# A change to a kernel

A Trainium2 kernel in raw Bass. Each change is traced through the code before it is run; then its result is given, and at the end why.

## The inputs

The reference program's inputs, by name, type and shape:

~~~text
x: float32 [12500, 256]
src: int32 [200000]
dst: int32 [200000]
L0_gnn_eps: float32 [1]
L0_gnn_W1: float32 [256, 512]
L0_gnn_b1: float32 [512]
L0_gnn_W2: float32 [512, 256]
L0_gnn_b2: float32 [256]
L0_gnn_gamma: float32 [256]
L0_gnn_beta: float32 [256]
L0_ffn_gate_w: float32 [256, 8]
L0_ffn_gate_b: float32 [8]
L0_ffn_w1: float32 [8, 256, 1024]
L0_ffn_b1: float32 [8, 1024]
L0_ffn_w2: float32 [8, 1024, 256]
L0_ffn_b2: float32 [8, 256]
~~~

## The kernel

This version passes the check below. Parts that the changes do not touch are left out, as marked.

~~~python
import math
from contextlib import ExitStack
from dataclasses import dataclass
import numpy as np
import concourse.bass as bass
from concourse import mybir
ALU = mybir.AluOpType
ACT = mybir.ActivationFunctionType
AX = mybir.AxisListType
RMAX = bass.bass_isa.ReduceOp.max
F32 = mybir.dt.float32
F16 = mybir.dt.float16
I32 = mybir.dt.int32
P = 128
N = 12500
D = 256
NE = 200000
NX = 8
F = 1024
CAP = -(-5 * N // (4 * NX))
# ... lines 21 to 24 left out
QT = 4
QN = QT * P
NQ = -(-N // QN)
NB = NQ * QT
# ... lines 29 to 37 left out
FIRST = tuple(sum(sum(tiles) for tiles in UNIT_TILES[:u]) for u in range(NU + 1))
HT = FIRST[NU]
# ... lines 40 to 49 left out
NG = -(-(ET - HT) // GT)
# ... lines 51 to 60 left out
SLOTS = QN * -(-CAP // QN)
SG = SLOTS // QN
ROW = D + 12
R5 = 5
# ... lines 65 to 67 left out
assert NQ % R5 == 0 and D == 2 * P and PAD_DST >= N
assert EP % PT == 0 and HT % PT == 0 and HI * P >= N and KEY <= 2 * D
MIX = 4
PIECES = 2
TILES, MIXED = {}, {}
# ... lines 73 to 85 left out
ORDER = sorted(AT, key=lambda q: AT[q]) + [NQ - 1]
assert sorted(ORDER) == list(range(NQ)) and PIECES * RG * MIX * XK == HI - HI % XK
# ... lines 88 to 98 left out
def walk(engine, stages, count, ring):
    def step(s):
        for stage, lag in stages:
            if 0 <= s - lag < count:
                stage(s - lag, (s - lag) % ring, (s - lag) // ring)
    for s in range(ring):
        step(s)
    with engine.Fori(1, count // ring - 1) as it:
        for j in range(ring):
            for stage, lag in stages:
                stage(it * ring + j - lag, (j - lag) % ring, it if j >= lag else it - 1)
    for s in range(count - ring, count + max(lag for _, lag in stages)):
        step(s)
def wait_count(engine, sem, value, register, step=1):
    if isinstance(value, int):
        engine.wait_ge(sem, value)
    else:
        engine.wait_ge(sem, register)
        engine.reg_add(register, register, step)
def counter(engine, name, start):
    register = engine.alloc_register(name)
    engine.reg_mov(register, start)
    return register
def at(q, n=1):
    return bass.ds(q * n, n)
def kernel_program(nc, x, src, dst, src_tail, dst_tail, eps, W1, b1, W2, b2, gamma, beta, gate_w, gate_b,
                   w1, xb1, w2, xb2, out):
    table = nc.dram_tensor("table", (P, NB, 2 * D), F16, kind="Internal").ap()
    rows_of = nc.dram_tensor("rows_of", (P, EP), I32, kind="Internal").ap()
    targets = nc.dram_tensor("targets", (P, EP), I32, kind="Internal").ap()
    buf = nc.dram_tensor("slot_rows", (NX * SLOTS, ROW), F32, kind="Internal").ap()
    with ExitStack() as whole:
# ... lines 131 to 137 left out
        halves = Halves(keep("halves", [P, 4, 2, DK * F], F16), keep("b1_two", [P, 2, FC], F32),
                        keep("tile_words", [1, NX // 2], I32))
        with ExitStack() as gnn:
            def hold(name, shape, dt):
                return gnn.enter_context(nc.sbuf_tensor(name, shape, dt))
            nodes = hold("nodes", [P, NQ, QT * D], F32)
            stats = hold("stats", [P, DK, NQ * 6], F32)
            gam = hold("gam", [P, DK], F32)
            bet = hold("bet", [P, DK], F32)
            with ExitStack() as edges:
                def lend(name, shape, dt):
                    return edges.enter_context(nc.sbuf_tensor(name, shape, dt))
                words, cols = halves.lend(I32, NG), halves.lend(I32, HG)
                plan = Plan(
                    cold=lend("cold", [P, NG * GT], F32), key=lend("key", [P, HT], F32), low=lend("low", [P, HT], F32),
                    words=words, cols=cols,
                    unit=lend("unit", [P, NU], I32), least=lend("least", [P, NG], F32),
                    above=lend("above", [P, NG], F32), below=lend("below", [P, NG], F32),
                    upper=lend("upper", [P, NU], F32), lower=lend("lower", [P, NU], F32),
                    general=lend("general", [P, 1], I32), base=lend("base", [P, NB], F32),
# ... lines 158 to 163 left out
                with ExitStack() as signals:
                    norm = stage_norm(nc, signals, x, src, dst, src_tail, dst_tail, eps, b1, b2, gamma, beta, table,
# ... lines 166 to 168 left out
                    stage_edges(nc, norm, halves, table, rows_of, targets, buf, ident, nodes, plan, stats, w1f, w2f, W1, W2, W1s,
# ... lines 170 to 223 left out
def stage_norm(nc, signals, x, src, dst, src_tail, dst_tail, eps, b1, b2, gamma, beta, table, rows_of, targets,
               ident, epsc, nodes, plan, halves, w1f, w2f, W1s, W2s, b1s, b2s, gam, bet):
    with ExitStack() as ctx:
        def sb(name, shape, dt):
            return ctx.enter_context(nc.sbuf_tensor(name, shape, dt))
        def sem(name):
            return signals.enter_context(nc.semaphore(name))
        xin = flat32(plan.counts).bitcast(F32)[:, 0:R5 * QT * D].rearrange("p (r t d) -> p r t d", r=R5, t=QT)
        src_all = flat32(w1f).bitcast(I32)[:, 0:EP]
        dsti = flat32(w2f).bitcast(I32)[:, 0:EP]
        ranges_of = flat32(w1f).bitcast(I32)[:, EP:EP + NP]
# ... lines 235 to 240 left out
        row_no = halves.lend(I32, EP)
# ... lines 242 to 247 left out
        block = rest[:, HT:HT + 2 * NP].bitcast(I32).rearrange("p (a n) -> p a n", a=2)
        block8 = rest[:, HT + 2 * NP:HT + 2 * NP + 2 * NG].rearrange("p (a n) -> p a n", a=2)
        hot_min = flat32(W2s)[:, 0:HT]
        bound = flat32(W2s)[:, HT:HT + NG]
        gmin = flat32(W1s)[:, 0:HG]
        gmini = flat32(W1s).bitcast(I32)[:, HG:2 * HG]
        spans = flat32(W1s)[:, 2 * HG:2 * HG + NG]
        spani = flat32(W1s).bitcast(I32)[:, 2 * HG + NG:2 * HG + 2 * NG]
        blocki = flat32(W2s).bitcast(I32)[:, HT + NG:HT + 3 * NG].rearrange("p (a g) -> p a g", a=2)
# ... lines 257 to 264 left out
        turnf = sb("n_turnf", [P, NU], I32)
# ... lines 266 to 275 left out
        def norm_sync(sp):
            def load(q, j, rnd):
                if not (isinstance(rnd, int) and rnd == 0):
                    sp.wait_ge(s_xn, q - R5 + 1)
                if isinstance(q, int) and q == NQ - 1:
                    sp.dma_start(xin[:, j, 0, :], x[q * QN:q * QN + P, :]).then_inc(s_x[j], 16)
                    sp.dma_start(xin[0:N - q * QN - P, j, 1, :], x[q * QN + P:N, :]).then_inc(s_x[j], 16)
# ... lines 283 to 289 left out
            for q in range(2):
                load(q, q, 0)
# ... lines 292 to 296 left out
            for q in range(2, R5):
                load(q, q, 0)
            for it in range(1, NQ // R5 - 1):
                for j in range(R5):
                    store(it * R5 + j - R5, j, it - 1)
                    load(it * R5 + j, j, it)
# ... lines 303 to 306 left out
            for q in range(NQ - R5, NQ):
                store(q - R5, q % R5, q // R5 - 1)
                load(q, q % R5, q // R5)
            for q in range(NQ - R5, NQ):
                store(q, q % R5, q // R5)
            for j in range(R5):
                sp.wait_ge(s_tab[j], 16 * (NQ // R5))
            sp.wait_ge(s_kept, 32)
        def norm_gpsimd(pool):
# ... lines 316 to 320 left out
            for a, b, least in BOUNDS:
                nc.gpsimd.memset(bound[:, a:b], float(least)).then_inc(s_const, 1)
# ... lines 323 to 338 left out
        def norm_scalar(act):
# ... lines 340 to 358 left out
            normed = counter(act, "n_normed", R5)
            walk(act, [(std, 0), (parts, 1)], NQ, R5)
            act.wait_ge(s_w, 64)
        def norm_vector(dve):
# ... lines 363 to 365 left out
            stat_seen = counter(dve, "n_stat_seen", R5 + 1)
# ... lines 367 to 374 left out
            def stat(q, j, rnd):
                if isinstance(q, int) and q == NQ - 1:
# ... lines 377 to 386 left out
            def norm(q, j, rnd):
# ... lines 388 to 398 left out
            def extremes():
# ... lines 400 to 402 left out
                for tiles, a, b in ((ends[:, hot_to], 0, HT // PT), (plan.cold[:, :], HT // PT, NP)):
                    by_four = tiles.rearrange("p (g t) -> p g t", t=PT)
# ... lines 405 to 409 left out
                dve.sem_inc(s_ends, 1)
            def sources():
# ... lines 412 to 419 left out
                dve.sem_inc(s_rows, 1)
                then(nc.vector.scalar_tensor_tensor(out=kone, in0=high, scalar=float(TW), in1=ends[:, hot_to],
                                                    op0=ALU.mult, op1=ALU.add))
            def windows():
# ... lines 424 to 446 left out
                then(nc.vector.tensor_tensor(wrong[3], block8[:, 0, :], bound, ALU.add))
# ... lines 448 to 493 left out
            def columns():
# ... lines 495 to 509 left out
            walk(dve, [(stat, 0), (norm, 1), (low, 2), (ranges, 0)], NQ, R5)
            windows()
            words()
            columns()
            dve.wait_ge(s_rng, link[0])
            dve.sem_inc(s_plan, 1)
        return Norm(norm_sync, norm_gpsimd, norm_scalar, norm_vector, s_tab, s_kept, s_lo, s_self, s_plan, s_id)
def stage_edges(nc, norm, halves, table, rows_of, targets, buf, ident, nodes, plan, stats, w1f, w2f, W1, W2, W1s, W2s, b1s,
                b2s):
    with ExitStack() as ctx:
        def sb(name, shape, dt):
            return ctx.enter_context(nc.sbuf_tensor(name, shape, dt))
        def psum(name, shape, dt):
            return ctx.enter_context(nc.psum_tensor(name, shape, dt))
        def sem(name):
            return ctx.enter_context(nc.semaphore(name))
        OR = 6
        BANKS = 4
        LAST = P * -(-(N - (NQ - 1) * QN) // P)
# ... lines 529 to 534 left out
        ranges_of = flat32(w1f).bitcast(I32)[:, EP:EP + NP]
        counts = plan.counts
        got = halves.lend(F16, RG, GT, 2 * D)
        idx = halves.lend(I32, RG, GT)
# ... lines 539 to 545 left out
        some = sb("e_some", [P, 2, PT], I32)
# ... lines 547 to 549 left out
        product = tally[:, BANKS - 1, :]
# ... lines 551 to 571 left out
        def ring_at(shift):
            return bass.ds(nc.s_assert_within(shift, 0, P - 1, skip_runtime_bounds_check_because="a remainder"), P)
# ... lines 574 to 579 left out
        def tiles_at(n, r):
            tiles = TILES.get(n, ())
            parts = (0, 0, 1, 2) if n in SPREAD or n == 0 else (0, 1, 2, 3)
            return tiles[len(tiles) * parts[r] // parts[RG]:len(tiles) * parts[r + 1] // parts[RG]]
# ... lines 584 to 594 left out
        with nc.Block() as block:
            @block.sync
            def _(sp):
                norm.sync(sp)
                def indices(n, r):
                    first = n * (RG * GT) + (HT + r * GT)
                    sp.dma_start(idx[:, r, :], rows_of[:, bass.ds(first, GT)]).then_inc(s_idx[r], 16)
                for r in range(RG):
                    indices(0, r)
                sp.wait_ge(norm.s_plan, 1)
# ... lines 605 to 630 left out
            def _(pool):
                norm.gpsimd(pool)
                pool.wait_ge(norm.s_kept, 32)
                nc.gpsimd.memset(zero[:, :], 0.0).then_inc(s_zero, 1)
                def gather(r):
                    for t in range(GT):
                        pool.indirect_dma_start(
                            got[:, r, t, :], None, table.rearrange("p h d -> (p h) d"),
                            bass.IndirectOffsetOnAxis(ap=idx[:, r, t:t + 1], axis=0)).then_inc(s_got[r], 16)
# ... lines 640 to 642 left out
                pinned = counter(pool, "pinned", 32)
                pool.wait_ge(norm.s_plan, 1)
                with pool.If(general_rounds(pool) > 0):
                    with pool.Fori(0, general_rounds(pool)):
                        pool.wait_ge(s_pin, pinned)
                        pool.reg_add(pinned, pinned, 32)
                        for t in range(PT):
                            pool.indirect_dma_start(
                                some_rows[:, t, :], None, table.rearrange("p h d -> (p h) d"),
                                bass.IndirectOffsetOnAxis(ap=some[:, 0, t:t + 1], axis=0)).then_inc(s_pgot, 16)
                    pool.wait_ge(s_zero, 1)
                done = counter(pool, "done", 2)
                free = counter(pool, "free", 1)
                have = counter(pool, "have", 32)
                with pool.Fori(0, SINGLE // RG):
                    for r in range(RG):
                        pool.wait_ge(s_idx[r], have)
                        pool.wait_ge(s_sum, done)
                        pool.reg_add(done, done, 1)
                        gather(r)
                    pool.reg_add(have, have, 16)
                with pool.Fori(0, NG // RG - SINGLE // RG - 1):
                    for r in range(RG):
                        pool.wait_ge(s_idx[r], have)
                        pool.wait_ge(s_free, free)
                        pool.reg_add(free, free, 1)
                        gather(r)
                    pool.reg_add(have, have, 16)
# ... lines 671 to 675 left out
            def _(pe):
                turn = counter(pe, "turn", 1)
                pe.sem_inc(s_pfree, 1)
                pe.wait_ge(s_init, 1)
                pe.wait_ge(norm.s_plan, 1)
                pe.wait_ge(norm.s_id, 2)
                with pe.If(general_rounds(pe) > 0):
                    with pe.Fori(0, general_rounds(pe)) as g:
                        first, end_ = block_range(pe, pe.value_load(ranges_of[0:1, at(g)], min_val=0, max_val=1 << 14))
                        pe.wait_ge(s_pgot, g * (16 * PT) + 16 * PT)
                        with pe.Fori(first, end_):
                            pe.wait_ge(s_phot, turn)
                            pe.wait_ge(s_padd, turn)
                            pe.reg_add(turn, turn, 1)
# ... lines 690 to 695 left out
                        pe.wait_ge(s_psum, pe.snap(pe.snap(turn) - 1))
                        pe.sem_inc(s_pfree, 1)
                    pe.reg_mov(turn, 1)
                pe.sem_inc(s_tile, OR)
                pe.sem_inc(s_used, 2)
# ... lines 701 to 712 left out
                def gathered(n, r):
# ... lines 714 to 716 left out
                    pe.reg_add(left, windows, 0)
                    with pe.Fori(0, left):
                        place = pe.snap(turn) % 2
                        pe.wait_ge(s_hot, turn)
                        pe.wait_ge(s_add, turn)
                        pe.reg_add(turn, turn, 1)
# ... lines 723 to 728 left out
                    pe.wait_ge(s_sum, turn)
                    pe.sem_inc(s_free, 1)
# ... lines 731 to 736 left out
                def piece(number):
# ... lines 738 to 741 left out
                    for k in range(width):
                        ins = nc.tensor.matmul(product, counts[:, k0 + k, 0:P], part[:, number % 2, k, :],
# ... lines 744 to 769 left out
                pe.reg_mov(turn, SINGLE + 1)
# ... lines 771 to 783 left out
                quad(NQ - 1, LAST)
            @block.scalar
            def _(act):
                norm.scalar(act)
                act.wait_ge(norm.s_lo, NQ)
                act.wait_ge(norm.s_self, 1)
# ... lines 790 to 813 left out
                act.wait_ge(norm.s_plan, 1)
# ... lines 815 to 823 left out
                quad(NQ - 1, LAST)
            @block.vector
            def _(dve):
                norm.vector(dve)
                turn = counter(dve, "turn", 1)
                last = counter(dve, "last", 0)
                nc.vector.memset(sums[:, :, :], 0.0).then_inc(s_init, 1)
                dve.wait_ge(s_init, 1)
                for q in range(OWN, NQ):
                    nc.vector.tensor_scalar(nodes[:, q, :], nodes[:, q, :], plan.selfs[:, 0:1], None,
                                            ALU.mult).then_inc(s_own2, 1)
                dve.wait_ge(norm.s_kept, 32)
                dve.wait_ge(s_own, OWN)
                dve.wait_ge(s_own2, NQ - OWN)
                def one_hot(rows, number, place, tiles, s_made):
                    nc.vector.tensor_scalar(rel[:, place, 0:tiles], rows, plan.base[:, block_no(number)], None,
                                            ALU.subtract).then_inc(s_made, 1)
                    dve.wait_ge(s_made, turn)
                    for t in range(tiles):
# ... lines 843 to 849 left out
                dve.sem_inc(s_padd, 1)
                with dve.If(general_rounds(dve) > 0):
                    with dve.Fori(0, general_rounds(dve)) as g:
# ... lines 853 to 856 left out
                        with dve.Fori(first, end_) as number:
                            one_hot(somef[:, :], dve.snap(number), 0, PT, s_prel).then_inc(s_phot, 1)
                            dve.wait_ge(s_psum, turn)
                            dve.wait_ge(s_padd, turn)
                            add_sums(0, dve.snap(number)).then_inc(s_padd, 1)
                            dve.reg_add(turn, turn, 1)
                    dve.wait_ge(s_padd, turn)
                    nc.vector.memset(sums[:, 0, 0:D], 0.0).then_inc(s_cleared, 1)
                    dve.wait_ge(s_cleared, 1)
                    dve.reg_mov(turn, 1)
                dve.sem_inc(s_sum, 1)
                dve.sem_inc(s_add, 1)
                dve.reg_mov(turn, SINGLE + 1)
                last_group = counter(dve, "last_group", SINGLE - 1)
# ... lines 871 to 878 left out
                def gathered_once(number):
# ... lines 880 to 892 left out
                    dve.reg_mov(last, dve.snap(word % P))
                def gathered(n, r):
# ... lines 895 to 898 left out
                    with dve.Fori(0, windows) as window:
                        place = dve.snap(dve.snap(turn) % 2)
# ... lines 901 to 903 left out
                        dve.wait_ge(s_rel, turn)
# ... lines 905 to 908 left out
                        dve.wait_ge(s_sum, turn)
                        dve.wait_ge(s_add, turn)
                        add_window(dve.snap(1 - place), group_no(dve.snap(last_group))).then_inc(s_add, 1)
                        dve.reg_mov(last, dve.snap(block + window))
                        dve.reg_mov(last_group, group)
                        dve.reg_add(turn, turn, 1)
# ... lines 915 to 924 left out
                def count(group):
# ... lines 926 to 930 left out
                    place = counts[:, :, bass.ds(column, TW)]
# ... lines 932 to 948 left out
                def spread(u, turns):
                    first = dve.snap(dve.value_load(plan.unit[0:1, u:u + 1], min_val=0, max_val=N) // P)
# ... lines 951 to 970 left out
                for n in range(NIT):
                    if n in MIXED and MIXED[n][1] == 0:
                        fold(MIXED[n][0])
                    for r in range(RG):
# ... lines 975 to 980 left out
                        if n in SPREAD and r == 0:
                            spread(SPREAD[n], n * RG + 2 if n * RG < SINGLE else turn)
                        for q in quads_at(n, r):
                            quad(q, n * RG + r + 2 if n * RG < SINGLE else turn)
                dve.wait_ge(s_sum, turn)
                dve.wait_ge(s_add, turn)
                then(add_window(dve.snap(dve.snap(dve.snap(turn) + 1) % 2), group_no(dve.snap(last_group))))
                quad(NQ - 1, turn)
                measure(NQ - 1, N - (NQ - 1) * QN)
@dataclass
class Route:
# ... lines 992 to 997 left out
    s_scat: object
# ... lines 999 to 1006 left out
def stage_route(nc, signals, x, gate_w, gate_b, buf, out, ident, epsc, nodes, stats, gam, bet, w1, xb1, w2, w1f, w2f,
                b1f, halves):
    with ExitStack() as ctx:
        def sb(name, shape, dt):
            return ctx.enter_context(nc.sbuf_tensor(name, shape, dt))
        def psum(name, shape, dt):
            return ctx.enter_context(nc.psum_tensor(name, shape, dt))
        def sem(name):
            return signals.enter_context(nc.semaphore(name))
# ... lines 1016 to 1050 left out
        tiles = sb("r_tiles", [1, 2, NX], I32)
        pad = sb("r_pad", [P, NB], F32)
        offset = sb("r_offset", [P, NB], F32)
        slots = sb("r_slots", [P, R5, QT], I32)
# ... lines 1055 to 1064 left out
        s_scat = [sem(f"r_scat{j}") for j in range(R5)]
# ... lines 1066 to 1071 left out
        def route_sync(sp):
# ... lines 1073 to 1075 left out
            def load(q, j, rnd):
                if not (isinstance(rnd, int) and rnd == 0):
                    sp.wait_ge(s_x2, q - R5 + 1)
                if isinstance(q, int) and q == NQ - 1:
                    sp.dma_start(xin[:, j, 0, :], x[q * QN:q * QN + P, :]).then_inc(s_x[j], 16)
                    sp.dma_start(xin[0:N - q * QN - P, j, 1, :], x[q * QN + P:N, :]).then_inc(s_x[j], 16)
# ... lines 1082 to 1084 left out
            def store(q, j, rnd):
                sp.wait_ge(s_x2, q + 1)
                if isinstance(q, int) and q == NQ - 1:
                    sp.dma_start(out[q * QN:q * QN + P, :], row[:, j, 0, 0:D]).then_inc(s_out[j], 16)
                    sp.dma_start(out[q * QN + P:N, :], row[0:N - q * QN - P, j, 1, 0:D]).then_inc(s_out[j], 16)
# ... lines 1090 to 1092 left out
            walk(sp, [(load, 0), (store, 3)], NQ, R5)
            for j in range(R5):
                sp.wait_ge(s_out[j], 16 * (NQ // R5) + (16 if j == (NQ - 1) % R5 else 0))
            for j in range(R5):
                sp.wait_ge(s_scat[j], 16 * QT * (NQ // R5))
        def route_gpsimd(pool):
# ... lines 1099 to 1108 left out
            bound = pool.to_reg(NX * SLOTS - 1)
            def scatter(q, j):
                pool.wait_ge(s_slot, q + 1)
                for t in range(QT):
                    pool.indirect_dma_start(
                        buf, bass.IndirectOffsetOnAxis(ap=slots[:, j, t:t + 1], axis=0), row[:, j, t, :], None,
                        bounds_check=bound, oob_is_err=False).then_inc(s_scat[j], 16)
            pool.wait_ge(s_rows, 1)
            for q in range(NQ):
                scatter(q, q % R5)
        def route_tensor(pe):
            def turn(q, j, rnd):
# ... lines 1121 to 1161 left out
            walk(pe, [(turn, 1), (counts, 4), (gate, 3), (turn_back, 2)], NQ, R5)
            pe.wait_ge(s_slot, NQ)
            nc.tensor.matmul(count[:, 0, :], ones[:, :], seen[:, NQ % R5, :], start=True, stop=True).then_inc(s_count, 1)
        def route_scalar(act):
# ... lines 1166 to 1170 left out
            def norm(q, j, rnd):
# ... lines 1172 to 1189 left out
            def columns(q, j, rnd):
# ... lines 1191 to 1194 left out
            walk(act, [(columns, 3), (rows, 2), (norm, 0), (std, 1)], NQ, R5)
# ... lines 1196 to 1198 left out
        def route_vector(dve):
# ... lines 1200 to 1215 left out
            nc.vector.tensor_scalar(pad[:, :], node1[:, :], float(N), SKIP, ALU.is_gt,
# ... lines 1217 to 1222 left out
            stat_seen = counter(dve, "r_stat_seen", R5)
            def add(q, j, rnd):
                dve.wait_ge(s_turn, q + 1)
                if isinstance(q, int) and q == NQ - 1:
# ... lines 1227 to 1229 left out
                if not (isinstance(rnd, int) and rnd == 0):
                    dve.wait_ge(s_out[j], rnd * 16)
                    dve.wait_ge(s_scat[j], rnd * (16 * QT))
# ... lines 1233 to 1242 left out
            def low_columns(q, j, rnd):
# ... lines 1244 to 1247 left out
            def norm(q, j, rnd):
# ... lines 1249 to 1319 left out
                placed(p, 2, nc.vector.tensor_reduce(pos[:, :], mine[:, :, :], AX.X, ALU.add))
                placed(p, 2)
                placed(p, 3, nc.vector.scalar_tensor_tensor(out=slot[:, :], in0=best[:, :], scalar=-float(SLOTS),
                                                            in1=pos[:, :], op0=ALU.mult, op1=ALU.add))
                placed(p, 4, nc.vector.tensor_scalar(over[:, :], pos[:, :], float(CAP), SKIP, ALU.is_gt, ALU.mult))
                placed(p, 4)
                placed(p, 5, nc.vector.tensor_tensor(slot2[:, :], slot[:, :], over[:, :], ALU.add))
                placed(p, 6, nc.vector.tensor_scalar(row[:, i, :, D + 2], node1[:, at(p, QT)], 1.0, None, ALU.mult))
                placed(p, 6)
                nc.vector.tensor_tensor(slots[:, i, :], slot2[:, :], offset[:, at(p, QT)],
                                        ALU.add).then_inc(s_slot, 1)
            walk(dve, [(low_columns, 3), (add, 1), (route, 3), (norm, 1)], NQ, R5)
            last_slots(NQ - 1, (NQ - 1) % R5)
            dve.wait_ge(s_count, NQ + 1)
            nc.vector.tensor_scalar(tiles[:, 0, :], count[0:1, 0, :], float(CAP), float(P - 1), ALU.min,
                                    ALU.add).then_inc(s_tiles, 1)
            dve.wait_ge(s_tiles, 1)
            nc.vector.tensor_scalar(tiles[:, 1, :], tiles[:, 0, :], 7, None, ALU.arith_shift_right).then_inc(s_tiles, 1)
# ... lines 1338 to 1343 stand in the diff
                                           in1=halves.w1h[:, 0, :, :], op0=ALU.mult, op1=ALU.subtract)
            nc.vector.scalar_tensor_tensor(out=halves.w2l[:, 0, :, :], in0=w2f[:, :, :], scalar=W_SCALE,
                                           in1=halves.w2h[:, 0, :, :], op0=ALU.mult, op1=ALU.subtract).then_inc(s_split, 1)
        return Route(route_sync, route_gpsimd, route_tensor, route_scalar, route_vector, s_out, s_scat, s_whi, s_split,
                     s_tiles)
def stage_experts(nc, route, buf, w1, xb1, w2, xb2, out, ident, w1f, w2f, b1f, halves):
    with ExitStack() as ctx:
        def sb(name, shape, dt):
            return ctx.enter_context(nc.sbuf_tensor(name, shape, dt))
        def psum(name, shape, dt):
            return ctx.enter_context(nc.psum_tensor(name, shape, dt))
        def sem(name):
            return ctx.enter_context(nc.semaphore(name))
        NS = NX * SG
        R8 = 2 * SG
        RR = 4
        RW = R8
        MB = 4
        GUARD, META = 6, 5
        w1h, w1l, w2h, w2l, b1s, words = halves.w1h, halves.w1l, halves.w2h, halves.w2l, halves.b1, halves.words
        b2s = sb("x_b2s", [P, 2, D], F32)
        row = sb("x_row", [P, RW, QT, ROW], F32)
        xn = sb("x_xn", [P, QT, D], F32)
        xTh = sb("x_xTh", [P, 2, DK, QN], F16)
        xTl = sb("x_xTl", [P, 2, DK, QN], F16)
        midf = sb("x_midf", [P, MB, QN], F32)
        midh = sb("x_midh", [P, 2, FC, QN], F16)
        midl = sb("x_midl", [P, 2, FC, QN], F16)
        ex = sb("x_ex", [P, QT, NX], F32)
        tot = sb("x_tot", [P, QT], F32)
        prob = sb("x_prob", [P, RW, QT], F32)
        gone = sb("x_gone", [P, QT], F32)
        nodei = sb("x_nodei", [P, RW, QT], I32)
        share = sb("x_share", [P, RW, QT], F32)
        b2p = sb("x_b2p", [P, 2, QT, D], F32)
        y = sb("x_y", [P, QT, D], F32)
        up1 = sb("x_up1", [P, QT, D], F32)
# ... lines 1381 to 1393 stand in the diff
            sem("x_down_s"), sem("x_exp"), sem("x_meta"), sem("x_yv"), sem("x_res_s"))
        def expert(j, rnd):
            return rnd * 2 + j // SG
        def tile_counts(engine):
            word = engine.alloc_register("round_word")
            engine.wait_ge(s_tiles, 3)
            def take(s, j, rnd):
                if j == 0:
                    engine.reg_mov(word, engine.value_load(words[0:1, at(rnd)], min_val=0, max_val=1023))
            def branch(own, j, work, skip, steps=1):
                if j == 0:
                    engine.reg_mov(own, word)
                used = engine.snap(engine.snap(own) % 32) if j < SG else engine.snap(engine.snap(own) // 32)
                base = j % SG * QT
                def between(low, high):
                    if high - low == 1:
                        return work(high * QT // steps) if high else skip()
                    middle = (low + high + 1) // 2
                    with engine.If(used > base + (middle - 1) * QT // steps):
                        between(middle, high)
                    with engine.Else():
                        between(low, middle)
                between(-1, steps)
            return take, branch
        with nc.Block() as block:
            @block.sync
            def _(sp):
                route.sync(sp)
                def weights(s, j, rnd):
                    e = expert(j, rnd)
                    if j % SG or (isinstance(s, int) and e + 1 >= NX):
                        return
                    if isinstance(s, int) and e == 0:
                        sp.wait_ge(s_split, 1)
                    else:
                        sp.wait_ge(s_res, e * SG)
                    fetch(e + 1, (j // SG + 1) % 2)
                def fetch(e, h):
                    load_expert(sp, nc, w1, xb1, w2, w1f, w2f, b1f, e, s_w)
                    bias(e, h)
                def bias(e, h):
                    sp.dma_start(b2s[:, h, :], xb2[at(e), :].broadcast_to((P, D))).then_inc(s_w, 16)
                def load(s, j, rnd):
                    if not (isinstance(s, int) and s < RW):
                        sp.wait_ge(s_res, s - RW + 1)
# ... lines 1439 to 1449 stand in the diff
                bound = pool.to_reg(N - 1)
                def low_hidden(s, j, rnd):
                    def work(tiles):
                        cols = slice(0, tiles * P)
                        if not (isinstance(s, int) and s < 2):
                            pool.wait_ge(s_down, s - 1)
                        for c in range(FC):
                            pool.wait_ge(s_mid, s * FC + c + 1)
                            nc.gpsimd.tensor_tensor(midl[:, j % 2, c, cols], midf[:, c % MB, cols], midh[:, j % 2, c, cols],
                                                    ALU.subtract).then_inc(s_mlo, 1)
                    def skip():
                        if not (isinstance(s, int) and s == 0):
                            pool.wait_ge(s_mlo, s * FC)
                        pool.sem_inc(s_mlo, FC)
                    branch(lows, j, work, skip, 2)
                def scatter(s, j, rnd):
                    def work(tiles):
# ... lines 1467 to 1489 stand in the diff
                take, branch = tile_counts(pe)
                ups = pe.alloc_register("ups_word")
                downs = pe.alloc_register("downs_word")
                def turn(s, j, rnd):
                    pe.wait_ge(s_xn, s + 1)
                    if not (isinstance(s, int) and s == 0):
                        pe.wait_ge(s_xlo, s)
                    for k in range(DK):
                        for t in range(QT):
                            ins = nc.tensor.transpose(turned[:, k, t * P:(t + 1) * P],
                                                      xn[:, t, k * P:(k + 1) * P], ident[:, :])
                    ins.then_inc(s_turn, 1)
                def product_up(s, j, rnd):
                    h = j // SG
                    def work(tiles):
                        pe.wait_ge(s_split, expert(j, rnd) + 1)
                        pe.wait_ge(s_xlo, s + 1)
                        for c in range(FC):
# ... lines 1508 to 1511 left out
                            for n, (w, x, k) in enumerate(passes):
                                ins = nc.tensor.matmul(up[:, c % MB, 0:tiles * P], w[:, h, k, cols],
                                                       x[:, j % 2, k, 0:tiles * P],
                                                       start=(n == 0), stop=(n == len(passes) - 1))
                            ins.then_inc(s_up, 1)
                    def skip():
                        if not (isinstance(s, int) and s == 0):
                            pe.wait_ge(s_up, s * FC)
                        pe.sem_inc(s_up, FC)
                    branch(ups, j, work, skip, QT)
                def product_down(s, j, rnd):
                    h = j // SG
                    def work(tiles):
                        pe.wait_ge(s_mlo, s * FC + FC)
                        if not (isinstance(s, int) and s == 0):
                            pe.wait_ge(s_yv, (s - 1) * GUARD + 1)
                        for t in range(tiles):
                            rows = slice(t * P, (t + 1) * P)
                            passes = [(m, w, k) for k in range(FC)
                                      for m, w in ((midh, w2h), (midh, w2l), (midl, w2h))]
                            for n, (m, w, k) in enumerate(passes):
                                ins = nc.tensor.matmul(down[:, t, :], m[:, j % 2, k, rows], w[:, h, k, :],
                                                       start=(n == 0), stop=(n == len(passes) - 1))
                        ins.then_inc(s_down, 1)
                    def skip():
                        if not (isinstance(s, int) and s == 0):
# ... lines 1538 to 1544 stand in the diff
                take, branch = tile_counts(act)
                mids = act.alloc_register("mids_word")
                def columns(s, j, rnd):
                    act.wait_ge(s_turn, s + 1)
                    if not (isinstance(s, int) and s < 2):
                        act.wait_ge(s_up, s * FC - FC)
                    nc.scalar.activation(xTh[:, j % 2, :, :], turned[:, :, :], ACT.Identity,
                                         scale=X_SCALE).then_inc(s_xT, 1)
                def expo(s, j, rnd):
                    act.wait_ge(s_row[j], rnd * 16 + 16)
                    if not (isinstance(s, int) and s == 0):
                        act.wait_ge(s_meta, s * META)
                    nc.scalar.activation(ex[:, :, :], row[:, j, :, D + 4:ROW], ACT.Exp).then_inc(s_exp, 1)
                def hidden(s, j, rnd):
                    h = j // SG
                    def work(tiles):
                        cols = slice(0, tiles * P)
                        if not (isinstance(s, int) and s < 2):
# ... lines 1563 to 1574 left out
                        if not (isinstance(s, int) and s < 2):
                            act.wait_ge(s_yv, (s - 2) * GUARD + 1)
                        for t in range(QT):
                            ins = nc.scalar.activation(b2p[:, j % 2, t, :], b2s[:, h, :], ACT.Identity,
                                                       scale=prob[:, j, t:t + 1])
                        ins.then_inc(s_b2p, 1)
                    def skip():
                        if not (isinstance(s, int) and s == 0):
                            act.wait_ge(s_mid, s * FC)
                            act.wait_ge(s_b2p, s)
                        act.sem_inc(s_mid, FC)
                        act.sem_inc(s_b2p, 1)
                    branch(mids, j, work, skip, 2)
                def split(s, j, rnd):
                    e = expert(j, rnd) + 1
                    if j % SG or (isinstance(s, int) and e >= NX):
                        return
                    if not (isinstance(s, int) and e == 1):
                        act.wait_ge(s_down, (e - 1) * SG)
                    high_weights(e, (j // SG + 1) % 2)
                def high_weights(e, h):
                    act.wait_ge(s_w, e * 64 + 16)
# ... lines 1597 to 1603 stand in the diff
                take, branch = tile_counts(dve)
                ends = dve.alloc_register("ends_word")
                firsts = dve.alloc_register("firsts_word")
                def norm(s, j, rnd):
                    dve.wait_ge(s_row[j], rnd * 16 + 16)
                    if not (isinstance(s, int) and s == 0):
                        dve.wait_ge(s_turn, s)
                    for t in range(QT):
                        ins = nc.vector.tensor_scalar(xn[:, t, :], row[:, j, t, 0:D], row[:, j, t, D:D + 1],
                                                      row[:, j, t, D + 1:D + 2], ALU.mult, ALU.add)
                    ins.then_inc(s_xn, 1)
                def split(s, j, rnd):
                    e = expert(j, rnd) + 1
                    if j % SG or (isinstance(s, int) and e >= NX):
                        return
                    low_weights(e, (j // SG + 1) % 2)
                def low_weights(e, h):
                    dve.wait_ge(s_whi, e + 1)
                    nc.vector.tensor_scalar(b1s[:, h, :], b1f[:, :], MID_SCALE, None, ALU.mult)
                    nc.vector.scalar_tensor_tensor(out=w1l[:, h, :, :], in0=w1f[:, :, :], scalar=W_SCALE,
                                                   in1=w1h[:, h, :, :], op0=ALU.mult, op1=ALU.subtract)
                    nc.vector.scalar_tensor_tensor(out=w2l[:, h, :, :], in0=w2f[:, :, :], scalar=W_SCALE,
                                                   in1=w2h[:, h, :, :], op0=ALU.mult, op1=ALU.subtract
                                                   ).then_inc(s_split, 1)
                def low_columns(s, j, rnd):
                    dve.wait_ge(s_xT, s + 1)
                    nc.vector.scalar_tensor_tensor(out=xTl[:, j % 2, :, :], in0=turned[:, :, :], scalar=X_SCALE,
                                                   in1=xTh[:, j % 2, :, :], op0=ALU.mult, op1=ALU.subtract
                                                   ).then_inc(s_xlo, 1)
# ... lines 1633 to 1639 stand in the diff
                    dve.wait_ge(s_meta, s * META + 2)
                    nc.vector.reciprocal(prob[:, j, :], tot[:, :]).then_inc(s_meta, 1)
                    nc.vector.scalar_tensor_tensor(out=nodei[:, j, :], in0=row[:, j, :, D + 2], scalar=-1.0,
                                                   in1=gone[:, :], op0=ALU.add, op1=ALU.add).then_inc(s_meta, 1)
# ... lines 1644 to 1651 stand in the diff
                        dve.wait_ge(s_b2p, s + 1)
                        if not (isinstance(s, int) and s == 0):
                            dve.wait_ge(s_res, s)
                        for t in range(tiles):
                            ins = nc.vector.scalar_tensor_tensor(out=y[:, t, :], in0=down[:, t, :], scalar=share[:, j, t:t + 1],
                                                                 in1=b2p[:, j % 2, t, :], op0=ALU.mult, op1=ALU.add)
                        ins.then_inc(s_yv, 1)
                    def skip():
                        if not (isinstance(s, int) and s == 0):
                            dve.wait_ge(s_yv, s * GUARD)
                        dve.sem_inc(s_yv, 1)
                    branch(firsts, j, work, skip)
                def finish(s, j, rnd):
                    r = j % RR
                    def then(k, ins):
                        ins.then_inc(s_yv, 1)
                        dve.wait_ge(s_yv, s * GUARD + k)
                    def work(tiles):
                        some = slice(0, tiles)
                        if isinstance(s, int) and s < RR:
                            dve.wait_ge(s_still, 2)
                        wait_count(dve, s_yv, s * GUARD + 1, made_seen, GUARD)
                        nc.vector.tensor_scalar(up1[:, some, :], y[:, some, :], 0.0, 1e4, ALU.is_gt, ALU.mult).then_inc(s_yv, 1)
                        nc.vector.tensor_scalar(dn1[:, some, :], y[:, some, :], 0.0, -1e4, ALU.is_lt, ALU.mult).then_inc(s_yv, 1)
                        then(4, nc.vector.tensor_scalar(fine[:, some, :], y[:, some, :], 0.0, 0.0, ALU.mult, ALU.is_equal))
                        nc.vector.tensor_tensor(up1[:, some, :], up1[:, some, :], dn1[:, some, :], ALU.add).then_inc(s_yv, 1)
# ... lines 1678 to 1684 stand in the diff
                        if not isinstance(s, int):
                            dve.reg_add(made_seen, made_seen, GUARD)
                            dve.reg_add(guard_seen, guard_seen, GUARD)
                        if not (isinstance(s, int) and s == 0):
                            dve.wait_ge(s_res, s)
# ... lines 1690 to 1696 stand in the diff
    from concourse.bass_utils import run_bass_kernel_spmd
    def edge_tiles(a):
        a = np.asarray(a)
        return np.ascontiguousarray(a[:EFULL * P].reshape(EFULL, P).T), np.ascontiguousarray(a[EFULL * P:, None])
    src_full, src_tail = edge_tiles(src)
    dst_full, dst_tail = edge_tiles(dst)
    arrays = {
        "x": x, "src": src_full, "dst": dst_full, "src_tail": src_tail, "dst_tail": dst_tail, "eps": L0_gnn_eps,
        "W1": L0_gnn_W1, "b1": L0_gnn_b1, "W2": L0_gnn_W2, "b2": L0_gnn_b2, "gamma": L0_gnn_gamma,
        "beta": L0_gnn_beta, "gate_w": L0_ffn_gate_w, "gate_b": L0_ffn_gate_b, "w1": L0_ffn_w1, "xb1": L0_ffn_b1,
        "w2": L0_ffn_w2, "xb2": L0_ffn_b2,
    }
    nc = bacc.Bacc("TRN2", target_bir_lowering=False, num_devices=1)
    ins, aps = {}, {}
    for name, a in arrays.items():
        a = np.ascontiguousarray(a)
        ins[f"in_{name}"] = a
        aps[name] = nc.dram_tensor(f"in_{name}", a.shape, mybir.dt.from_np(a.dtype), kind="ExternalInput").ap()
    out = nc.dram_tensor("out", (N, D), F32, kind="ExternalOutput").ap()
    kernel_program(nc, out=out, **aps)
    return run_bass_kernel_spmd(nc, [ins], core_ids=[0]).results[0]["out"]
~~~

## The check

Each version is built for the chip and then run in the instruction-level simulator with its race detector on. The run must end, and the outputs must be finite and agree with the reference within bounds. A version can fail by a data race, a semaphore race, a deadlock, NaN or inf, wrong values, a read of memory that it has not written, or a refusal by the build. The simulator fills memory that was never written with NaN and refuses most reads of bytes that still belong to an earlier tile.

## Change 1, to the kernel above

~~~diff
--- before.py
+++ after.py
@@ -1338,6 +1338,8 @@
             dve.wait_ge(s_tiles, 2)
             nc.vector.scalar_tensor_tensor(out=halves.words[:, :], in0=tiles[:, 1, 1:NX:2], scalar=32.0,
                                            in1=tiles[:, 1, 0:NX:2], op0=ALU.mult, op1=ALU.add).then_inc(s_tiles, 1)
+            for j in range(R5):
+                dve.wait_ge(s_scat[j], 16 * QT * (NQ // R5))
             dve.wait_ge(s_whi, 1)
             nc.vector.tensor_scalar(halves.b1[:, 0, :], b1f[:, :], MID_SCALE, None, ALU.mult)
             nc.vector.scalar_tensor_tensor(out=halves.w1l[:, 0, :, :], in0=w1f[:, :, :], scalar=W_SCALE,
@@ -1381,13 +1383,13 @@
         dn1 = sb("x_dn1", [P, QT, D], F32)
         fine = sb("x_fine", [P, QT, D], I32)
         res = sb("x_res", [P, RR, QT, D], F32)
-        still = sb("x_still", [16, D], F32)
+        nowhere = sb("x_nowhere", [16, 1], I32)
         s_still, s_b2p = sem("x_still_s"), sem("x_b2p_s")
         turned = psum("x_turned", [P, DK, QN], F32)
         up = psum("x_up", [P, MB, QN], F32)
         down = psum("x_down", [P, QT, D], F32)
         s_row = [sem(f"x_row{j}") for j in range(RW)]
-        s_scat = [sem(f"x_scat{j}") for j in range(RW)]
+        s_scat, s_landed = sem("x_scat"), sem("x_landed")
         s_w, s_whi, s_split, s_tiles = sem("x_w"), route.s_whi, route.s_split, route.s_tiles
         s_xn, s_turn, s_xT, s_xlo, s_up, s_mid, s_mlo, s_down, s_exp, s_meta, s_yv, s_res = (
             sem("x_xn_s"), sem("x_turn"), sem("x_xT_s"), sem("x_xlo"), sem("x_up_s"), sem("x_mid_s"), sem("x_mlo"),
@@ -1439,11 +1441,11 @@
                     sp.dma_start(row[:, j, :, :],
                                  buf[at(s, QN), :].rearrange("(t p) d -> p t d", p=P)).then_inc(s_row[j], 16)
                 bias(0, 0)
-                walk(sp, [(load, 0), (weights, 4)], NS, R8)
+                walk(sp, [(load, 0), (weights, 3)], NS, R8)
             @block.gpsimd
             def _(pool):
                 route.gpsimd(pool)
-                ready = counter(pool, "x_ready", R8 + 1 - 4)
+                ready = counter(pool, "x_ready", R8 + 1 - 3)
                 take, branch = tile_counts(pool)
                 lows = pool.alloc_register("lows_word")
                 sent = pool.alloc_register("sent_word")
@@ -1467,23 +1469,24 @@
                         for t in range(tiles):
                             pool.indirect_dma_start(
                                 out, bass.IndirectOffsetOnAxis(ap=nodei[:, j, t:t + 1], axis=0),
-                                res[:, j % RR, t, :], None, bounds_check=bound, oob_is_err=False).then_inc(s_scat[j], 16)
-                        skip(tiles)
-                    def skip(tiles=0):
-                        for t in range(tiles, QT):
-                            pool.indirect_dma_start(
-                                out, bass.IndirectOffsetOnAxis(ap=nodei[0:16, j, t:t + 1], axis=0),
-                                still[:, :], None, bounds_check=bound, oob_is_err=False
-                            ).then_inc(s_scat[j], 16)
+                                res[:, j % RR, t, :], None, bounds_check=bound, oob_is_err=False).then_inc(s_scat, 16)
+                        pool.reg_add(sent_now, sent_now, 16 * QT)
                     wait_count(pool, s_res, s + 1, ready)
-                    branch(sent, j, work, skip)
+                    pool.reg_mov(sent_before, sent_now)
+                    branch(sent, j, work, lambda: None)
+                    pool.wait_ge(s_scat, sent_before)
+                    pool.sem_inc(s_landed, 1)
                 pool.wait_ge(s_row[0], 16)
-                nc.gpsimd.memset(still[:, :], 0.0).then_inc(s_still, 1)
                 nc.gpsimd.memset(res[:, :, :, :], 0.0).then_inc(s_still, 1)
+                nc.gpsimd.memset(nowhere[:, :], N + 1).then_inc(s_still, 1)
                 pool.wait_ge(s_still, 2)
-                walk(pool, [(take, 0), (low_hidden, 2), (scatter, 4)], NS, R8)
-                for j in range(RW):
-                    pool.wait_ge(s_scat[j], 16 * QT * (NS // RW))
+                pool.indirect_dma_start(out, bass.IndirectOffsetOnAxis(ap=nowhere[:, :], axis=0), res[0:16, 0, 0, :], None,
+                                        bounds_check=bound, oob_is_err=False).then_inc(s_scat, 16)
+                sent_now = counter(pool, "x_sent_now", 16)
+                sent_before = counter(pool, "x_sent_before", 16)
+                walk(pool, [(take, 0), (low_hidden, 1), (scatter, 3)], NS, R8)
+                pool.wait_ge(s_scat, sent_now)
+                pool.sem_inc(s_landed, 1)
             @block.tensor
             def _(pe):
                 route.tensor(pe)
@@ -1538,7 +1541,7 @@
                             pe.wait_ge(s_down, s)
                         pe.sem_inc(s_down, 1)
                     branch(downs, j, work, skip, QT)
-                walk(pe, [(take, 0), (turn, 1), (product_up, 2), (product_down, 3)], NS, R8)
+                walk(pe, [(take, 0), (turn, 0), (product_up, 1), (product_down, 2)], NS, R8)
             @block.scalar
             def _(act):
                 route.scalar(act)
@@ -1597,7 +1600,7 @@
                     nc.scalar.activation(w1h[:, h, :, :], w1f[:, :, :], ACT.Identity, scale=W_SCALE)
                     nc.scalar.activation(w2h[:, h, :, :], w2f[:, :, :], ACT.Identity, scale=W_SCALE
                                          ).then_inc(s_whi, 1)
-                walk(act, [(take, 0), (expo, 0), (columns, 1), (hidden, 2), (split, 4)], NS, R8)
+                walk(act, [(take, 0), (expo, 0), (columns, 0), (hidden, 1), (split, 3)], NS, R8)
             @block.vector
             def _(dve):
                 route.vector(dve)
@@ -1633,7 +1636,7 @@
                 def meta(s, j, rnd):
                     dve.wait_ge(s_exp, s + 1)
                     if not (isinstance(s, int) and s < RW):
-                        dve.wait_ge(s_scat[j], rnd * (16 * QT))
+                        dve.wait_ge(s_landed, s - RW + 2)
                     nc.vector.tensor_reduce(tot[:, :], ex[:, :, :], AX.X, ALU.add).then_inc(s_meta, 1)
                     nc.vector.tensor_scalar(gone[:, :], row[:, j, :, D + 2], 0.5, SKIP, ALU.is_lt,
                                             ALU.mult).then_inc(s_meta, 1)
@@ -1644,8 +1647,8 @@
                     dve.wait_ge(s_meta, s * META + 3)
                     nc.vector.tensor_scalar(share[:, j, :], prob[:, j, :], 1.0 / (MID_SCALE * W_SCALE), None,
                                             ALU.mult).then_inc(s_meta, 1)
-                made_seen = counter(dve, "x_made_seen", (R8 - 4) * GUARD + 1)
-                guard_seen = counter(dve, "x_guard_seen", (R8 - 4) * GUARD + 5)
+                made_seen = counter(dve, "x_made_seen", (R8 - 3) * GUARD + 1)
+                guard_seen = counter(dve, "x_guard_seen", (R8 - 3) * GUARD + 5)
                 def product(s, j, rnd):
                     def work(tiles):
                         dve.wait_ge(s_down, s + 1)
@@ -1678,7 +1681,7 @@
                         wait_count(dve, s_yv, s * GUARD + 5, guard_seen, GUARD)
                         then(6, nc.vector.copy_predicated(up1[:, some, :], fine[:, some, :], y[:, some, :]))
                         if not (isinstance(s, int) and s < RR):
-                            dve.wait_ge(s_scat[(j - RR) % RW], (rnd + j // RR) * (16 * QT))
+                            dve.wait_ge(s_landed, s - RR + 2)
                         nc.vector.tensor_tensor(res[:, r, some, :], up1[:, some, :], row[:, j, some, 0:D],
                                                 ALU.add).then_inc(s_res, 1)
                     def skip():
@@ -1690,7 +1693,7 @@
                         dve.sem_inc(s_yv, GUARD - 1)
                         dve.sem_inc(s_res, 1)
                     branch(ends, j, work, skip, 2)
-                walk(dve, [(take, 0), (product, 4), (low_columns, 1), (norm, 0), (meta, 0), (split, 5), (finish, 4)], NS, R8)
+                walk(dve, [(take, 0), (norm, 0), (meta, 0), (split, 4), (product, 3), (finish, 3), (low_columns, 0)], NS, R8)
 def kernel(x, src, dst, L0_gnn_eps, L0_gnn_W1, L0_gnn_b1, L0_gnn_W2, L0_gnn_b2, L0_gnn_gamma, L0_gnn_beta,
            L0_ffn_gate_w, L0_ffn_gate_b, L0_ffn_w1, L0_ffn_b1, L0_ffn_w2, L0_ffn_b2):
     import concourse.bacc as bacc
~~~

### Trace

1. The hunks, in order.
- Route vector: adds waits on the route's `s_scat[j]` at `16 * QT * (NQ // R5)`.
- Buffers: `still` is replaced by `nowhere` [16, 1] I32. Eight `s_scat[j]` become one `s_scat`, plus `s_landed`.
- Sync: `weights` lag 4 to 3.
- Pool: `ready` starts at `R8 + 1 - 3`.
- Pool `scatter`: filler DMAs go, registers `sent_now` and `sent_before` come, with a wait on `s_scat` and an increment of `s_landed`. One dummy scatter reads `res[0:16, 0, 0, :]`. Lags 1 and 3.
- PE: lags 0, 1, 2.
- ACT: lags 0, 0, 1, 3.
- `meta`: waits `s_landed >= s - RW + 2` before writing `nodei[:, j]`.
- `made_seen`, `guard_seen`: start from `R8 - 3`.
- `finish`: waits `s_landed >= s - RR + 2` before writing `res[:, r]`.
- DVE walk: new order and lags.

2. Constants. CAP = 1954, SLOTS = 2048, SG = 4, NS = 32, R8 = RW = 8, RR = 4, NQ = 25. The new route wait is 16·4·5 = 320 per slot, the number of increments that 5 trips of 4 DMAs give. Those scatters need `s_slot`, which DVE raises earlier in its own stream, so the wait is reachable.

3. Register starts. The first looped step is 8, which runs `scatter(5)` and `finish(5)`. `scatter(5)` needs `s_res >= 6`, and 8 + 1 − 3 = 6. `finish(5)` needs 5·6 + 1 = 31 and 35, and the counters start at 31 and 35. All agree.

4. Does `sent_now += 16 * QT` match the DMAs issued? `branch(sent, j, work, lambda: None)` has `steps=1`. `between(-1, 1)` gives `middle = 0`, then either `between(0, 1)`, which is `work(4)`, or `between(-1, 0)`, which is the skip. So `tiles` is always 4 and each worked step adds 64 on both sides. A skipped step adds nothing on either. The final `wait_ge(s_scat, sent_now)` is reachable.

5. Can the new lags form a cycle? DVE step n runs `norm(n)`, `meta(n)`, `split(n-4)`, `product(n-3)`, `finish(n-3)`, `low_columns(n)`.
- `product(n-3)` needs `product_down(n-3)`, PE step n−1, which follows `turn(n-1)` and `product_up(n-2)`. These need `norm(n-1)`, `low_columns(n-2)` and `product(n-4)`, all from DVE step n−1 or earlier.
- `low_columns(n)` needs `columns(n)`, hence `turn(n)`, hence `norm(n)` and `low_columns(n-1)`; both precede it.
- Expert 1: `weights(0)` at SP step 3, ACT `split(0)` at step 3, DVE `split(0)` at step 4, `product_up(4)` at PE step 5. Expert 2: `weights(4)` needs `s_res >= 4`, from `finish(3)` at DVE step 6; DVE `split(4)` stands at step 8.
- `finish(4)` needs `s_landed >= 2`, raised at the end of `scatter(1)`, which needs `finish(1)`. `finish(31)` needs 29, from `scatter(28)`.
Every dependency points to an earlier place in the stream; no deadlock appears.

6. Weight staging under the shifted lags. The fetch of expert 2 overwrites `w1f` after `s_res >= 4`. DVE read `w1f` for expert 1 at step 4, ahead of `finish(1)`, and `finish(3)` comes two steps later on that engine. DVE's write of half h waits `s_whi`, which ACT raises after `s_down >= (e - 1) * SG`. The bodies of some ACT and PE waits are left out.

7. The dummy scatter, its operands. `nowhere` is set to 12501 and `res` to zero by two Pool memsets, and `pool.wait_ge(s_still, 2)` stands before the DMA. SBUF source, DRAM destination, GpSimd queue: legal for an indirect DMA. Index 12501 exceeds `bound` = 12499 and `oob_is_err=False`, so no row of `out` is written.

8. The dummy scatter, its source. It names `res[0:16, 0, 0, :]`. The next writer of those bytes is `finish(0)`: `tensor_tensor(res[:, r, some, :], ...)` with r = 0. Is that write ordered after the DMA's completion? The waits in `finish(0)` are `s_still >= 2`, which precedes the DMA's issue, and `s_yv`. The `s_landed` wait is skipped by `if not (isinstance(s, int) and s < RR)`. The indirect chain runs `low_hidden(0)`, `s_mlo`, `product_down(0)`, `s_down`, `product(0)`. It starts from Pool instructions issued after the DMA, and none of them waits on `s_scat`. The Trainium skill, "DMA: Bandwidth & Descriptors", gives the completion semaphore as the only ordering a kernel has for a DMA. The first wait on `s_scat` is in `scatter(0)`, behind `s_res >= 1`, which the write itself raises. The removed fillers read `still`, which nothing rewrote. Whether a row with an out-of-range index is fetched, the Trainium skill does not say; by its operand, the DMA reads `res` and nothing orders that read before the DVE write.

9. The shared `s_scat`, trip by trip.
- `scatter(0)`: `sent_before` = 16; four DMAs are issued, `sent_now` = 80; then `wait_ge(s_scat, 16)`. Five DMAs have been issued on the semaphore with no wait between them, and any 16 of 80 increments meet the wait.
- `scatter(1)`: `sent_before` = 80, four more DMAs are issued, then the wait for 80 of 144.
- A middle trip has the same form: wait for X with X + 64 issued.
- Only the last wait, at `sent_now`, covers everything.
The same page of the Trainium skill warns that with two DMAs in flight on one semaphore, early engine completions of the later one can fill the count before the earlier one has landed. So `s_landed = 2` does not prove that group 0 finished reading, yet `finish(4)` overwrites `res[:, 0]` and `meta(8)` overwrites `nodei[:, 0]` on such values. This is a semaphore race on every run.

10. Remaining places. The index arithmetic of `s_landed` is right in intent: `finish(s)` waits s − 2, the end of `scatter(s-3)`, meant to cover group s − 4. `xTl[:, j % 2]` is still guarded through `columns`, which waits `s_up`. SBUF use shrinks, and seven semaphores become free less one.

11. Weighing. Two faults stand. The write of `finish(0)` onto the dummy scatter's source comes first in time, since `scatter(0)` cannot issue or wait before `s_res >= 1`. It is unordered on every schedule, and it counts if the source of a skipped row is treated as read; the zero fill of `res` and of the old `still` before such scatters points that way. The ambiguous wait on `s_scat` follows at `scatter(0)` and is the failure if the first goes unrecorded. The forecast is a data race on `res[0:16, 0, 0, :]`, with the semaphore race a close second.

Verdict before the run: it fails with a data race (chance of passing: 10 in 100).

### Result

The version failed with a data race.

~~~text
RaceCondition: Single-core race (core 0)
WRITE(x_res) without proper synchronization with prior op READ(x_res) that updates x_scat to 16, but this WRITE only waited on x_scat >= 0. The prior op is SDMA packets on SWDGE queue 0 (qPoolDynamic) engines 0,1,2,3,4,5,6,7,8,9,10,11,12,13,14,15 (#1340 on engine 0).
Prior Instruction I-28657 :  PL DMACopy wait:S[x_still_s]>=2 out=[dt.float32@out_set:[[256, 12500], [1, 256]]] in=[dt.float32@x_res_set:[[4096, 16], [1, 256]], dt.int32@x_nowhere_set:[[1, 16], [1, 1]], R[Pool_val_12499_28651]] queue=qPoolDynamic mode=Copy oob_is_err=False cce_op=AluOpType.bypass single_packet=False ant_dge_precooked=False  update:S[x_scat]+=16
Current Instruction I-49986 : DVE TensorTensor wait:S[x_yv]>=6 out=[dt.float32@x_res_set:[[4096, 128], [1, 1024]]] in=[dt.float32@x_up1_set:[[1024, 128], [1, 1024]], dt.float32@x_row_set:[[8576, 128], [268, 4], [1, 256]]] op=AluOpType.add  update:S[x_res_s]++1
~~~

## Trying a fix

Step 8 found it: I-28657 is the dummy scatter through `nowhere`, reading `res[0:16, 0, 0, :]`; I-49986 is `finish(0)`, with `x_scat >= 0` known. Pool must await 16 before `low_hidden(0)`. Step 9's early-filled group count needs curing too, by waiting before each new issue.

~~~diff
--- before.py
+++ after.py
@@ -1473,8 +1473,7 @@
                         pool.reg_add(sent_now, sent_now, 16 * QT)
                     wait_count(pool, s_res, s + 1, ready)
-                    pool.reg_mov(sent_before, sent_now)
+                    pool.wait_ge(s_scat, sent_now)
+                    pool.sem_inc(s_landed, 1)
                     branch(sent, j, work, lambda: None)
-                    pool.wait_ge(s_scat, sent_before)
-                    pool.sem_inc(s_landed, 1)
                 pool.wait_ge(s_row[0], 16)
                 nc.gpsimd.memset(res[:, :, :, :], 0.0).then_inc(s_still, 1)
@@ -1483,6 +1482,6 @@
                 pool.indirect_dma_start(out, bass.IndirectOffsetOnAxis(ap=nowhere[:, :], axis=0), res[0:16, 0, 0, :], None,
                                         bounds_check=bound, oob_is_err=False).then_inc(s_scat, 16)
+                pool.wait_ge(s_scat, 16)
                 sent_now = counter(pool, "x_sent_now", 16)
-                sent_before = counter(pool, "x_sent_before", 16)
                 walk(pool, [(take, 0), (low_hidden, 1), (scatter, 3)], NS, R8)
                 pool.wait_ge(s_scat, sent_now)
~~~

The wait for 16 reaches `finish(0)` through `s_mlo`, `s_down` and `s_yv`. Each `scatter(s)` then awaits all issued increments before issuing more, so `s_landed = s + 1` still covers groups through s - 1, and `finish(4)` still gets its 2 from `scatter(1)`. No wait needs a later event, so no cycle is added. A further fault from the shifted lags, in left-out waits, is the remaining risk; a pass is likely. Chance of passing: 82 in 100.

The patched version failed with a semaphore race.

~~~text
SemaphoreRace: PE (I-34148) waits for semaphore $244 x_yv >= 19, which can be met by DVE (I-50153) (incremented it to 19) and also by DVE (I-50191) (incremented it to 24): on hardware the wait may pass after either.
~~~

### A second try, on top of the first

The `res` race is gone; a fault it hid now shows. PE's 19 is `(s - 1) * GUARD + 1` for `product_down(4)`, raised by `product(3)`, DVE I-50153. I-50191 lands on 24, a jump matching `dve.sem_inc(s_yv, GUARD - 1)` in skipped `finish(3)`. The branches differ: `product` has `steps=1` and works for `used > base - 4`, `finish` has 2 and needs `used > base - 2`. That skip waits only on `s_res`, so its sequencer increment can precede the product's completion. The old walk put `norm` and `meta`, the latter with waits on later DVE work, between them; the change's walk makes them adjacent. The skip must await `s * GUARD + 1`, as `work` does. Waiting there keeps the new order. The other printed skips already wait on their semaphore's earlier counts.

~~~diff
--- before.py
+++ after.py
@@ -1690,4 +1690,5 @@
                         if not (isinstance(s, int) and s == 0):
                             dve.wait_ge(s_res, s)
+                        dve.wait_ge(s_yv, s * GUARD + 1)
                         dve.sem_inc(s_yv, GUARD - 1)
                         dve.sem_inc(s_res, 1)
~~~

The jump of 5 now follows the increments that PE's wait counts, so it can no longer stand in for them. It also puts the skip's `s_res` increment behind `product(s)` and hence `meta(s)`. Both paths of `product(s)` raise `s_yv` to `s * GUARD + 1` before `finish(s)`, so the wait can be met on every step. Another fault from the shifted lags, in left-out lines or later groups, remains possible, though a pass is likelier. Chance of passing: 80 in 100.

The patched version passed the check.

The last run confirms the repairs together under this check, not on a chip; no run tested the moved `s_scat` wait alone. The patch cures both faults, but `scatter(s)` now issues only after the earlier group has landed, so their DMAs no longer overlap.

"The old walk put `norm` and `meta`" between the two holds only up to step 31. At step 32 only `low_columns(31)`, which waits on no later Vector instruction, stood between them, and from step 33 on `product` and `finish` were already adjacent. The new wait covers those groups too.

## Why change 1 failed

Two faults showed in turn.

**The dummy's source.** The Trainium skill, "DMA: Bandwidth & Descriptors", makes the full completion count the ordering that a kernel has for a DMA. That a source counts as read despite `oob_is_err=False` comes from the first message. Before the change no DMA read `res` ahead of `finish(0)`; the fillers read `still`. By the code, index 12501 exceeds `bound` = 12499, so the bytes reach no row of `out`; likely only the checker objects (not run on a chip).

**The skipped group's increment.** An increment that a wait did not count is safe when it is ordered after the wait, or after the increments that the wait counted. The sequencer's `sem_inc` in `skip()` was ordered after neither. With `base` = 12, a `used` of 9 or 10 lets `product` work while `finish` skips. Before the change, the waits of `meta` on later Vector instructions supplied the order while groups were still being loaded.

The trace in hindsight. Step 8 decided the first failure. Step 11 rested on a guess, that a skipped row's source counts as read; the first message settles this for the simulator, not for the chip.

Step 11's "Two faults stand" is one short, as the second message shows. Step 5 followed the new Vector order for deadlock, but the trace did not ask what orders `skip()` of `finish(s)` after a working `product(s)`. Comparing the `steps` of the two branches would have raised the question. Steps 5 and 6 rested partly on left-out ACT and PE waits.

The fault of step 9 was mended before any run reached it, so its "on every run" is not run. Its counts hold: 16 of 80, then 80 of 144. Its form for a middle trip, X with X + 64 issued, holds only where the group works: a skipped group issues nothing, so its wait covers all that was issued. In the patched version `pool.wait_ge(s_scat, sent_now)` stands before `branch(sent, ...)`, so each wait equals everything issued so far.

To carry over. When a change adds a dummy DMA whose source is a working buffer, find the next writer of those bytes and check that it waits, directly or through a chain, on that DMA's completion semaphore, above all on first trips where ring waits are skipped. Out-of-range indices did not exempt the source read from the race detector here. When a walk's order changes, check too what orders each skipped stage's `sem_inc` after the increments before it on the same semaphore, or after the waits that those increments meet.
